# A change to a kernel

A Trainium2 kernel in Tile. Each change is traced through the code before it is run; then its result is given, and at the end why.

## The reference

~~~python
import numpy as np
import jax
import jax.numpy as jnp
def _softmax(x, axis=-1):
    return jax.nn.softmax(x, axis=axis)
def _gelu(x):
    return jax.nn.gelu(x, approximate=True)
def _silu(x):
    return jax.nn.silu(x)
def _sigmoid(x):
    return jax.nn.sigmoid(x)
def _layernorm(x, axis=-1, eps=1e-05):
    m = jnp.mean(x, axis=axis, keepdims=True)
    v = jnp.var(x, axis=axis, keepdims=True)
    return (x - m) / jnp.sqrt(v + eps)
def _scatter_add(tgt, idx, src, axis=0):
    return tgt.at[idx].add(src)
def _segment_sum(src, seg, n):
    return jax.ops.segment_sum(src, seg, n)
kernel_name = 'mk_prb_d1_jaxref_r8_c9dc63'
def setup_inputs(seed: int=0):
    np.random.seed(seed)
    _w = jnp.asarray
    def _L0_attn_setup():
        import jax, jax.numpy as jnp
        import numpy as np
        HEADS = 16
        SCALE = 8.0
        EPS = 1e-12
        def _l2norm(t):
            n = jnp.sqrt(jnp.sum(t * t, axis=-1, keepdims=True))
            return t / jnp.maximum(n, EPS)
        key = jax.random.key(seed)
        k0, k1, k2, k3, k4 = jax.random.split(key, 5)
        b, n, d = (1, 512, 128)
        w_scale = 1.0 / np.sqrt(d)
        return {'x': jax.random.normal(k0, (b, n, d), dtype=jnp.float32), 'Wq': jax.random.normal(k1, (d, d), dtype=jnp.float32) * w_scale, 'Wk': jax.random.normal(k2, (d, d), dtype=jnp.float32) * w_scale, 'Wv': jax.random.normal(k3, (d, d), dtype=jnp.float32) * w_scale, 'Wo': jax.random.normal(k4, (d, d), dtype=jnp.float32) * w_scale}
    _L0_attn_in = _L0_attn_setup()
    def _L0_ffn_setup():
        import jax, jax.numpy as jnp
        import numpy as np
        B, S, H, M, E, K = (4, 256, 128, 512, 8, 2)
        key = jax.random.key(seed)
        ks = jax.random.split(key, 6)
        x = jax.random.normal(ks[0], (B, S, H), dtype=jnp.float32)
        Wr = jax.random.normal(ks[1], (E, H), dtype=jnp.float32) * (1.0 / np.sqrt(H))
        W1 = jax.random.normal(ks[2], (E, M, H), dtype=jnp.float32) * np.sqrt(2.0 / (H + M))
        b1 = jax.random.normal(ks[3], (E, M), dtype=jnp.float32) * 1e-06
        W2 = jax.random.normal(ks[4], (E, H, M), dtype=jnp.float32) * np.sqrt(2.0 / (H + M))
        b2 = jax.random.normal(ks[5], (E, H), dtype=jnp.float32) * 1e-06
        return {'x': x, 'Wr': Wr, 'W1': W1, 'b1': b1, 'W2': W2, 'b2': b2}
    _L0_ffn_in = _L0_ffn_setup()
    _d = {'L0_attn_x': _L0_attn_in['x'], 'L0_attn_Wq': _L0_attn_in['Wq'], 'L0_attn_Wk': _L0_attn_in['Wk'], 'L0_attn_Wv': _L0_attn_in['Wv'], 'L0_attn_Wo': _L0_attn_in['Wo'], 'L0_ffn_Wr': _L0_ffn_in['Wr'], 'L0_ffn_W1': _L0_ffn_in['W1'], 'L0_ffn_b1': _L0_ffn_in['b1'], 'L0_ffn_W2': _L0_ffn_in['W2'], 'L0_ffn_b2': _L0_ffn_in['b2']}
    _x0 = _d['L0_attn_x']
    _d['L0_attn_x'] = jax.random.normal(jax.random.fold_in(jax.random.key(seed), 1), (16, 512, 128), dtype=_x0.dtype)
    del _x0
    return _d
def reference(L0_attn_x, L0_attn_Wq, L0_attn_Wk, L0_attn_Wv, L0_attn_Wo, L0_ffn_Wr, L0_ffn_W1, L0_ffn_b1, L0_ffn_W2, L0_ffn_b2):
    def _L0_attn_ref(x, Wq, Wk, Wv, Wo):
        import jax, jax.numpy as jnp
        import numpy as np
        HEADS = 16
        SCALE = 8.0
        EPS = 1e-12
        def _l2norm(t):
            n = jnp.sqrt(jnp.sum(t * t, axis=-1, keepdims=True))
            return t / jnp.maximum(n, EPS)
        b, n, d = x.shape
        h = HEADS
        dh = d // h
        def proj(W):
            y = jnp.einsum('bnd,df->bnf', x, W)
            return y.reshape(b, n, h, dh).transpose(0, 2, 1, 3)
        q, k, v = (proj(Wq), proj(Wk), proj(Wv))
        q = _l2norm(q)
        k = _l2norm(k)
        sim = jnp.einsum('bhid,bhjd->bhij', q, k) * SCALE
        mask_value = -jnp.finfo(sim.dtype).max
        causal = jnp.triu(jnp.ones((n, n), dtype=bool), 1)
        sim = jnp.where(causal, mask_value, sim)
        attn = jax.nn.softmax(sim, axis=-1)
        o = jnp.einsum('bhij,bhjd->bhid', attn, v)
        o = o.transpose(0, 2, 1, 3).reshape(b, n, d)
        return jnp.einsum('bnf,fd->bnd', o, Wo)
    def _L0_ffn_ref(x, Wr, W1, b1, W2, b2):
        import jax, jax.numpy as jnp
        import numpy as np
        B, S, H, M, E, K = (4, 256, 128, 512, 8, 2)
        logits = jnp.einsum('bsh,eh->bse', x, Wr)
        probs = jax.nn.softmax(logits, axis=-1)
        top_v, top_i = jax.lax.top_k(probs, K)
        top_v = top_v / jnp.sum(top_v, axis=-1, keepdims=True)
        out = jnp.zeros_like(x)
        for e in range(E):
            w_e = jnp.sum(jnp.where(top_i == e, top_v, 0.0), axis=-1)
            h = jnp.einsum('bsh,mh->bsm', x, W1[e]) + b1[e]
            h = jax.nn.gelu(h, approximate=False)
            y = jnp.einsum('bsm,hm->bsh', h, W2[e]) + b2[e]
            out = out + y * w_e[..., None]
        return out
    x = L0_attn_x
    xn = _layernorm(x, axis=-1)
    x = x + _L0_attn_ref(xn, L0_attn_Wq, L0_attn_Wk, L0_attn_Wv, L0_attn_Wo) + _L0_ffn_ref(xn, L0_ffn_Wr, L0_ffn_W1, L0_ffn_b1, L0_ffn_W2, L0_ffn_b2)
    return x
_drawn_inputs = setup_inputs
def setup_inputs(seed=0):
    import zlib
    import numpy as np
    out = dict(_drawn_inputs(seed))
    spreads = {}
    factors = {}
    for name, (base, spread) in spreads.items():
        noise = np.random.default_rng([zlib.crc32(name.encode()), seed]).standard_normal(out[name].shape)
        drawn = base * np.exp(spread * noise) if base else spread * noise
        out[name] = jnp.asarray(drawn.astype(out[name].dtype))
    for name, factor in factors.items():
        out[name] = (out[name] * factor).astype(out[name].dtype)
    return out
~~~

## The kernel

This version passes the check below. Parts that the changes do not touch are left out, as marked.

~~~python
# ... lines 1 to 4 stand in the diff
from concourse.bass import ts
from concourse.masks import make_identity
from concourse._compat import with_exitstack
F32 = mybir.dt.float32
I32 = mybir.dt.int32
AF = mybir.ActivationFunctionType
ALU = mybir.AluOpType
AX = mybir.AxisListType
PSUM = bass.MemoryType.PSUM
HEADS = 16
SCALE = 8.0
L2_EPS = 1e-12
LN_EPS = 1e-5
# ... lines 18 to 32 left out
):
    nc = tc.nc
    B, S, D = x.shape
    E = wrT.shape[1]
    M = w1T.shape[2]
    P = 128
    NC = S // P
    NM = M // P
    DH = D // HEADS
    VW = 12
    TB = 32
    NQKV = 3 * D
    NG = 4
    GB = 4
    LAG = 2
    PAIR = 5
    PER = NG // 2 * PAIR
    T = B * S
    NT = B * NC
    BT = 2 * P
    NB = 2 * T // BT + E - 1
    NR = 3
    NFILL = -(-NB * BT // (P * NR))
    SLOTS = NFILL * P * NR
    ROW = D + 4
    FIRST = B - 3
    AHEAD = (FIRST - 1) // 2
    const = ctx.enter_context(tc.tile_pool(name="const", bufs=1))
    keep = ctx.enter_context(tc.tile_pool(name="keep", bufs=1))
    x_sb = []
    def load_x(b):
        t = keep.tile([P, NC, D], F32, tag=f"x{b}", name=f"x{b}")
        nc.sync.dma_start(t, x[b].rearrange("(c p) d -> p c d", p=P))
        x_sb.append(t)
    wall = const.tile([P, NQKV], F32, name="wall")
    wr_sb = const.tile([P, 32], F32, name="wr_sb")
    wo_sb = const.tile([P, D], F32, name="wo_sb")
    b1_sb = const.tile([P, E, NM], F32, name="b1_sb")
    nc.vector.memset(wr_sb, 0.0)
    nc.scalar.dma_start(wr_sb[:, :E], wrT)
    for n, w in enumerate((wq, wk, wv)):
        nc.scalar.dma_start(wall[:, n * D : (n + 1) * D], w)
# ... lines 75 to 78 left out
    dram = ctx.enter_context(
        tc.tile_pool(name="dram", bufs=1, space=bass.MemoryType.DRAM)
    )
    slots = dram.tile([SLOTS, ROW], F32, name="slots")
    results = dram.tile([2 * T, D], F32, name="results")
    ident = const.tile([P, P], F32, name="ident")
    make_identity(nc, ident)
    hm4 = const.tile([P, NG, P // (NG * DH)], F32, name="hm4")
    nc.gpsimd.memset(hm4, 1.0)
    for sign, base in ((1, 0), (-1, DH - 1)):
        nc.gpsimd.affine_select(
            out=hm4,
            in_=hm4,
# ... lines 92 to 98 left out
    nc.vector.tensor_reduce(hmask, hm4, AX.X, ALU.add)
# ... lines 100 to 116 left out
    xnT2 = [
        keep.tile([P, 2, S], F32, tag=f"xnT{b}", name=f"xnT{b}") for b in range(0, B, 2)
    ]
    xnT = [xnT2[b // 2][:, b % 2] for b in range(B)]
    pos = keep.tile([P, 2, NT], I32, name="pos")
    bexp = keep.tile([P, NB], F32, name="bexp")
    bexp_i = keep.tile([P, NB], I32, name="bexp_i")
    bias1 = keep.tile([P, NB, NM], F32, name="bias1")
    pool = lambda name, bufs, **kw: ctx.enter_context(
        tc.tile_pool(name=name, bufs=bufs, **kw)
    )
    p1 = pool("p1", 1)
    p2 = pool("p2", 2)
    sm = pool("sm", 2)
    exp_p = pool("exp_p", 8)
    ps_sim = pool("ps_sim", 3, space=PSUM)
    ps_av = pool("ps_av", 1, space=PSUM)
    ps_m = pool("ps_m", 1, space=PSUM)
    av = ps_av.tile([P, S], F32, name="av")
    nc.vector.memset(av, 0.0)
    def misc(name):
        return ps_m.tile([P, 512], F32, tag="misc", name=name)
    vaugs = [
        p1.tile([P, NC, HEADS, VW], F32, tag=f"vaug{n}", name=f"vaug{n}") for n in range(2)
    ]
    rctx = ExitStack()
    rs = rctx.enter_context(tc.tile_pool(name="rs", bufs=1))
    rows_all = rs.tile([P, NT, ROW], F32, name="rows")
    rows = [rows_all[:, b * NC : (b + 1) * NC] for b in range(B)]
    lg = rs.tile([P, NT, E], F32, name="lg")
    wsel = rs.tile([P, 2, NT], F32, name="wsel")
    sels = [rs.tile([P, NT, E], F32, tag=f"sel{k}", name=f"sel{k}") for k in range(2)]
    st = rs.tile([P, NT, 6], F32, name="st")
    rstd = rs.tile([P, NT], F32, name="rstd")
    shift = rs.tile([P, NT], F32, name="shift")
    ones = rs.tile([P, P], F32, name="ones")
    upper = rs.tile([P, P], F32, name="upper")
    count_up = rs.tile([P, NB], I32, name="count_up")
    iota_b = rs.tile([P, NB], F32, name="iota_b")
    steps_bt = rs.tile([P, T // BT], F32, name="steps_bt")
    back_e = rs.tile([P, E], F32, name="back_e")
    def scratch(name, n):
        return rs.tile([P, NB * E], F32, tag="scratch", name=name, bufs=2)[:, :n]
    def stats(b):
        for c in range(NC):
            nc.vector.bn_stats(st[:, b * NC + c], x_sb[b][:, c])
    def newton(y, var, t, steps=3):
        for _ in range(steps):
            nc.vector.tensor_mul(t, y, y)
            nc.vector.tensor_mul(t, t, var)
            nc.vector.scalar_tensor_tensor(y, t, 1.5, y, ALU.add, ALU.mult)
    def guess(y, var):
        nc.vector.tensor_scalar(
            y.bitcast(I32), var.bitcast(I32), -0.5, float(0x5F3759DF), ALU.mult, ALU.add
        )
        nc.vector.tensor_single_scalar(var, var, -0.5, ALU.mult)
# ... lines 173 to 198 stand in the diff
            to, what = rows[b][:, c, :D], x_sb[b][:, c]
            by, less = rstd[:, i : i + 1], shift[:, i : i + 1]
            if engine is nc.scalar:
                nc.scalar.activation(to, what, AF.Identity, bias=less, scale=by)
            elif engine is nc.vector:
                nc.vector.tensor_scalar(to, what, by, less, ALU.mult, ALU.add)
            else:
                on_pool(nc.gpsimd.tensor_scalar, to, what, by, less, ALU.mult, ALU.add)
    def turn_x(b, bank, copy):
        for c in range(NC):
            nc.tensor.transpose(bank[:, ts(c, P)], rows[b][:, c, :D], ident)
        copy(xnT[b], bank)
    turned = {}
    def logits(b0):
        lt = misc(f"lt{b0}")
        for g in range(GB):
            nc.tensor.matmul(
                lt[32 * g : 32 * g + 32], wr_sb, xnT[b0 + g], start=True, stop=True
            )
        ltT = turned[b0] = scratch(f"ltT{b0}", S)
        nc.vector.tensor_copy(ltT, lt)
    def turn_logits(b0):
        ltT = turned.pop(b0)
        pt = misc(f"lg{b0}")
        for c in range(NC):
            nc.tensor.transpose(pt[:, ts(c, P)], ltT[:, ts(c, P)], ident)
        nc.vector.tensor_copy(
            lg[:, b0 * NC : (b0 + GB) * NC].rearrange("p (g c) e -> p c g e", g=GB),
            pt.rearrange("p (c g w) -> p c g w", g=GB, w=32)[:, :, :, :E],
        )
    def route():
        three = [P, NT, E]
        wide = lambda t: t.unsqueeze(2).to_broadcast(three)
        tops = [rs.tile([P, NT], F32, name=f"mx{k}") for k in range(2)]
        at = rs.tile([P, NT], F32, name="at")
        have = {}
        def per_expert(name):
            return scratch(name, NT * E).rearrange("p (n e) -> p n e", e=E)
        def best(k):
            seen = have["rest"] if k else lg
            nc.vector.tensor_reduce(tops[k], seen, AX.X, ALU.max)
            val = have["val"] = per_expert(f"val{k}")
            nc.vector.tensor_tensor(val, seen, wide(tops[k]), ALU.is_equal)
        def pick(k):
            val = have["val"]
            nc.vector.tensor_mul(val, val, back_e.unsqueeze(1).to_broadcast(three))
            nc.vector.tensor_reduce(at, val, AX.X, ALU.max)
        def mark(k):
            nc.vector.tensor_tensor(sels[k], have["val"], wide(at), ALU.is_equal)
            if not k:
                nc.vector.tensor_scalar(
                    rows_all[:, :, D + 1], at, -1.0, float(E), ALU.mult, ALU.add
                )
                rest = have["rest"] = per_expert("rest")
                nc.vector.scalar_tensor_tensor(
                    rest, sels[0], -3.0e38, lg, ALU.mult, ALU.add
                )
        def weights():
            pr = have["pr"] = per_expert("pr")
            nc.vector.tensor_sub(pr, lg, wide(tops[0]))
            nc.scalar.activation(pr, pr, AF.Exp)
            for k in range(2):
# ... lines 261 to 308 stand in the diff
            many = T // BT
            more = scratch("more", E * many).rearrange("p (e n) -> p e n", n=many)
            nblk, start, end = (new(n, [P, E]) for n in ("nblk", "start", "end"))
            nc.vector.tensor_tensor(
                more,
                have["tot"].unsqueeze(2).to_broadcast([P, E, many]),
                steps_bt.unsqueeze(1).to_broadcast([P, E, many]),
                ALU.is_gt,
            )
            nc.vector.tensor_reduce(nblk, more, AX.X, ALU.add)
            sq = new("sq", [P, E, E])
            nc.vector.tensor_mul(sq, tri, nblk.unsqueeze(1).to_broadcast([P, E, E]))
            nc.vector.tensor_reduce(start, sq, AX.X, ALU.add)
# ... lines 322 to 332 stand in the diff
            mine = per_expert(f"mine{k}")
            at = new("slot_k", [P, NT])
            nc.vector.tensor_mul(mine, have["slot"], sels[k])
            nc.vector.tensor_reduce(at, mine, AX.X, ALU.add)
            nc.vector.tensor_copy(pos[:, k], at)
            if k:
# ... lines 339 to 373 stand in the diff
        with ExitStack() as order:
            if issued[0] is not None:
                order.enter_context(tc.issue_after(issued[0].ins))
            if not sent:
                for dma in issued[1]:
                    order.enter_context(tc.issue_after(dma.ins))
            ins = op(*args, **kw)
        if sent:
            issued[1].append(ins)
# ... lines 383 to 385 left out
    def send(k, i):
        dma = on_pool(
# ... lines 388 to 390 left out
            rows[i // NC][:, i % NC],
# ... lines 392 to 395 left out
    def apart(ins, group):
        tc.declare_no_dep(ins.ins, group=group, reason="rows of their own")
# ... lines 398 to 400 left out
    for r in range(0, NG, 2):
        stages += [
            ((r, 0, 0),), ((r, 1, 0), (r, 3, W3)), ((r, 2, 0), (r + 1, 2, W2)),
            ((r + 1, 0, 0),), ((r + 1, 1, 0), (r + 1, 3, W3)),
        ]
        n = len(stages) - PAIR
        sums_of += [
            ((n, 0),), ((n + 1, 0), (n + 1, 1)), ((n + 2, 0),),
# ... lines 409 to 430 stand in the diff
            nc.scalar.copy(s["qkv"][:, c], pp[:, :NQKV])
        heads = lambda t: t.rearrange("p c (h d) -> p c h d", d=DH)
        def squares(c):
            if not c:
                s["qkn"] = p1.tile([P, NC, 2 * D], F32, tag="qkn", name=f"qkn{b}")
            qk = s["qkv"][:, c, : 2 * D]
            on_pool(nc.gpsimd.tensor_mul, s["qkn"][:, c], qk, qk)
        def values(c):
            on_pool(
                nc.gpsimd.tensor_copy,
                vaug[:, c : c + 2, :, 0:DH],
                heads(s["qkv"][:, c : c + 2, 2 * D : 3 * D]),
            )
        n = NC * 2 * HEADS
        def sums():
            s["ss"] = sm.tile([P, n], F32, tag="ss", name=f"ss{b}", bufs=1)
# ... lines 447 to 452 stand in the diff
            guess(s["rn"], s["ss"])
        def root_step():
            t = sm.tile([P, n], F32, tag="t", name=f"t{b}")
            newton(s["rn"], s["ss"], t, 1)
        def scale():
            nc.vector.tensor_mul(
                heads(s["qkn"]),
                heads(s["qkv"][:, :, : 2 * D]),
                s["rn"].rearrange("p (c h) -> p c h", c=NC).unsqueeze(3).to_broadcast(
                    [P, NC, 2 * HEADS, DH]
                ),
            )
        def turn_q():
            pt = misc(f"qt{b}")
            for c in range(NC):
# ... lines 468 to 475 stand in the diff
            nc.vector.tensor_copy(s["kr"], pt)
        def alone(r):
# ... lines 478 to 491 stand in the diff
        s = live[b]
        halves = [
            ps_sim.tile([P, 2, S], F32, tag="sim", name=f"sim{b}_{n}_{h}")
            for h in range(2)
        ]
        for r, j, col in stages[n]:
            for g in range(NG):
                group = slice(32 * g, 32 * g + 32)
                nc.tensor.matmul(
                    halves[g // 2][:, g % 2, col : col + (NC - j) * P],
# ... lines 502 to 507 left out
        cols = [col for _, _, col in stages[n]]
        step = (cols[-1] - cols[0] or S) // P
        for h, half in enumerate(halves):
            ex = exp_p.tile([P, 2, S], F32, tag="ex", name=f"ex{b}_{n}_{h}")
            nc.scalar.activation(ex, half, AF.Exp, scale=SCALE)
            exps.append(ex)
        diags = [
            ex.rearrange("p h (j q) -> p h j q", q=P)[:, :, ::step] for ex in exps
        ]
        if n % PAIR in (1, 4) and not router and b < FIRST:
            masks.append(diags)
        elif n % PAIR in (1, 4):
# ... lines 520 to 525 left out
        else:
            for diag in diags:
                one = len(cols) == 1
# ... lines 529 to 536 left out
    def mask(diags):
        for diag in diags:
            nc.vector.tensor_mul(
                diag, diag, causal.unsqueeze(1).unsqueeze(1).to_broadcast([P, 2, 2, P])
            )
    def weigh(b, n):
        s = live[b]
        last = n % PAIR in (2, 4)
        for i, (m, part) in enumerate(sums_of[n]):
            r, j, col = stages[m][part]
            for g in range(NG):
                nc.tensor.matmul(
                    av[32 * g : 32 * g + VW, j * P :],
                    s["vaug"][:, j, NG * g + r],
                    s[m][g // 2][:, g % 2, col : col + (NC - j) * P],
# ... lines 552 to 554 left out
        if last:
            if not r:
                s["mid"] = p1.tile([P, NG, S], F32, tag="mid", name=f"mid{b}")
            nc.vector.transpose(s["mid"][:, r], av)
    NB32 = S // TB
    def finish(b):
        t0 = PER * b + PER + LAG
        s = live[b]
        cols = lambda t: t.rearrange("p r (c v) -> p r c v", v=TB)
        def divide():
            s["den"] = sm.tile([P, NG, NB32], F32, tag="den", name=f"den{b}", bufs=1)
            nc.vector.reciprocal(s["den"], cols(s["mid"])[:, :, :, DH])
        def product():
            s["o"] = p1.tile([P, NB32, NG, DH], F32, tag="o", name=f"o{b}")
            nc.vector.tensor_mul(
                s["o"],
                cols(s["mid"])[:, :, :, :DH].rearrange("p r c d -> p c r d"),
                s["den"].rearrange("p r c -> p c r").unsqueeze(3).to_broadcast(
# ... lines 573 to 575 left out
        def turn():
            s["oT"] = p1.tile([P, S], F32, tag="turned", name=f"oT{b}")
            nc.vector.transpose(s["oT"], s["o"].rearrange("p c r d -> p (c r d)"))
        def wout():
            po = misc(f"po{b}")
            for c in range(NC):
                nc.tensor.matmul(
                    po[:, ts(c, P)], s["oT"][:, ts(c, P)], wo_sb, start=True, stop=True
                )
# ... lines 585 to 594 stand in the diff
        xg = ep["w_p"].tile([P, 2, ROW], F32, tag="xg", name=f"xg{i}")
        both = xnT2[i % AHEAD]
        w1, w2 = both[:, 0], both[:, 1].rearrange("p (m d) -> p m d", d=D)
        bb = ep["w_p"].tile([P, D], F32, tag="bb", name=f"bb{i}")
        nc.sync.dma_start(
            xg, slots[i * BT : (i + 1) * BT].rearrange("(c p) w -> p c w", p=P)
        )
        nc.sync.dma_start(w1, w1T[:, bass.ds(e, 1)].rearrange("p a m -> p (a m)"))
        nc.sync.dma_start(
            both[:, 1], w2T[:, bass.ds(e, 1)].rearrange("p a m d -> p (a m d)")
        )
        nc.sync.dma_start(bb, b2[bass.ds(e, 1)].to_broadcast([P, D]))
        return dict(xg=xg, w1=w1, w2=w2, bb=bb)
    def turn_rows(i, s):
        pt = misc(f"xgt{i}")
        for c in range(2):
            nc.tensor.transpose(pt[:, ts(c, P)], s["xg"][:, c, :D], ident)
        s["xgT"] = ep["g_p"].tile([P, BT], F32, tag="xgT", name=f"xgT{i}")
        nc.vector.tensor_copy(s["xgT"], pt[:, :BT])
        s["to"] = ep["y_p"].tile([P, 2], I32, tag="to", name=f"to{i}")
        nc.vector.scalar_tensor_tensor(
            s["to"], s["xg"][:, :, D + 1], bexp[:, i : i + 1], s["xg"][:, :, D],
            ALU.not_equal, ALU.add,
        )
        s["gate"] = ep["y_p"].tile([P, 2], F32, tag="gate", name=f"gate{i}")
        nc.vector.scalar_tensor_tensor(
            s["gate"], s["xg"][:, :, D + 1], bexp[:, i : i + 1], s["xg"][:, :, D + 3],
            ALU.not_equal, ALU.mult,
        )
        nc.vector.tensor_add(s["gate"], s["gate"], s["xg"][:, :, D + 2])
    def hidden(i, s):
        half = ps_sim.tile([P, 2, S], F32, tag="sim", name=f"ph{i}")
        ph = half.rearrange("p a (b s) -> p (a b) s", s=BT)
        for m in range(NM):
            nc.tensor.matmul(ph[:, m], s["w1"][:, ts(m, P)], s["xgT"], start=True, stop=True)
        s["gT"] = ep["g_p"].tile([P, NM, BT], F32, tag="gT", name=f"gT{i}")
        for m in range(NM):
            nc.scalar.activation(
                s["gT"][:, m], ph[:, m], AF.Gelu, bias=bias1[:, i, m : m + 1]
            )
    def mix(i, s):
        py = av.rearrange("p (c d) -> p c d", d=D)
        for c in range(2):
            for m in range(NM):
                nc.tensor.matmul(
                    py[:, c], s["gT"][:, m, ts(c, P)], s["w2"][:, m],
                    start=(m == 0), stop=(m == NM - 1),
                )
        y = ep["y_p"].tile([P, 2, D], F32, tag="y", name=f"y{i}")
        nc.vector.tensor_add(
            y, py[:, :2], s["bb"].unsqueeze(1).to_broadcast([P, 2, D])
        )
        nc.vector.tensor_mul(y, y, s["gate"].unsqueeze(2).to_broadcast([P, 2, D]))
        for c in range(2):
            apart(
                nc.gpsimd.indirect_dma_start(
# ... lines 651 to 654 left out
                    bounds_check=2 * T - 1,
# ... lines 656 to 660 left out
    def first_blocks():
        for name, bufs in (("w_p", AHEAD), ("g_p", 2), ("y_p", 6)):
            ep[name] = ctx.enter_context(tc.tile_pool(name=name, bufs=bufs))
        for i in range(AHEAD - 1):
            got.append(fetch(i))
        turn_rows(0, got[0])
    def experts():
        for i in range(NB):
            hidden(i, got[i])
            if i == NB - 1:
                scores(FIRST, 0)
                pending.append((FIRST, 0))
            else:
                turn_rows(i + 1, got[i + 1])
            if i < LAG:
                weigh(*pending.pop(0))
# ... lines 677 to 682 left out
            if n < NB:
                got.append(fetch(n))
        mix(NB - 1, got[NB - 1])
        late.extend((0, lambda n=n: combine(n)) for n in range(FIRST))
    brought = {}
    def bring(b):
        yt = ep["g_p"].tile([P, NC, 2, D], F32, tag="yt", name=f"yt{b}")
        nc.sync.dma_start(
            yt,
            results[2 * S * b : 2 * S * (b + 1)].rearrange(
# ... lines 693 to 696 left out
    def combine(b):
        if not brought:
            bring(b)
        if b + 1 < B:
            bring(b + 1)
        yt = brought.pop(b)
        for k in range(2):
            nc.vector.tensor_add(x_sb[b], x_sb[b], yt[:, :, k])
        nc.sync.dma_start(out[b].rearrange("(c p) d -> p c d", p=P), x_sb[b])
    ctx.enter_context(
        tc.manual_schedule(
            engines={
                mybir.EngineType.PE, mybir.EngineType.SP,
                mybir.EngineType.DVE, mybir.EngineType.Activation,
            }
        )
    )
    nc.gpsimd.memset(ones, 1.0)
    nc.gpsimd.affine_select(
        out=upper, in_=ones, compare_op=ALU.is_gt, fill=0.0, base=0,
# ... lines 717 to 723 stand in the diff
            channel_multiplier=per_partition,
        )
        nc.vector.tensor_copy(out, count_up[:, :n])
    fill = scratch("fill", NR * ROW).rearrange("p (r w) -> p r w", w=ROW)
    nc.gpsimd.memset(fill, 0.0)
    nc.gpsimd.memset(fill[:, :, D : D + 1], float(2 * T))
    for k in range(NFILL):
        nc.sync.dma_start(
            slots[k * P * NR : (k + 1) * P * NR].rearrange("(p r) w -> p r w", r=NR),
            fill,
        )
# ... lines 735 to 798 stand in the diff
        if b is not None:
            for _ in range(2 if t % PAIR == 1 or t % PER == 4 else 1):
                if sends:
                    sends.pop(0)()
            if (b, n) != (FIRST, 0):
                scores(b, n)
                pending.append((b, n))
        if side:
            side.pop(0)()
        for diags in due_masks:
            mask(diags)
# ... lines 810 to 826 stand in the diff
        finish(b)
        if b == FIRST:
            while sends:
                sends.pop(0)()
            rctx.close()
            for diags in masks:
                mask(diags)
# ... lines 834 to 836 left out
            late.sort(key=lambda x: x[0])
        for n in range(PER):
            stage(PER * b + n, b, n)
    t = PER * B
# ... lines 841 to 843 left out
    while plan or late:
        due(t)
        t += 1
def kernel(**inputs):
    import numpy as np
    import concourse.bacc as bacc
    from concourse.bass_utils import run_bass_kernel_spmd
    P = 128
# ... lines 852 to 854 left out
    E, M, D = w1.shape
    laid_out = {
# ... lines 857 to 861 left out
        "wrT": np.asarray(inputs["L0_ffn_Wr"]).T,
        "w1T": w1.transpose(2, 0, 1),
        "b1T": b1.reshape(E, M // P, P).transpose(2, 0, 1),
        "w2T": w2.reshape(E, D, M // P, P).transpose(3, 0, 2, 1),
# ... lines 866 to 868 left out
    arrays, args = {}, []
    for name, a in laid_out.items():
        a = np.ascontiguousarray(a)
        arrays[f"in_{name}_dram"] = a
        args.append(
            nc.dram_tensor(
# ... lines 875 to 878 left out
    args.append(nc.dram_tensor("out_0_dram", shape, F32, kind="ExternalOutput").ap())
    with tile.TileContext(nc) as tc:
        attention_moe_kernel(tc, *args)
    r = run_bass_kernel_spmd(nc, [arrays], core_ids=[0])
    return r.results[0]["out_0_dram"]
~~~

## The check

Each version is built for the chip and then run in the instruction-level simulator with its race detector on. The run must end, and the outputs must be finite and agree with the reference within bounds. A version can fail by a data race, a semaphore race, a deadlock, NaN or inf, wrong values, a read of memory that it has not written, or a refusal by the build. The simulator fills memory that was never written with NaN and refuses most reads of bytes that still belong to an earlier tile. Tile gives a tile its slot at its first write; tiles of one tag take their slots in the order in which the code first writes them, while other ready work may be reordered; a deadlock over slots is found when the kernel is built. The race detector takes semaphore waits and drains, with what follows from them, as order. Queue order serves between TensorE's matmuls and transposes, except in the row-tile case below; on another engine it does not order a compute instruction's write after an earlier compute instruction's read, whatever the distance. It also counts as data races, when nothing orders them, two engines on one PSUM bank and 32-partition quadrant, reads included; two matmuls from different row tiles of one tiling mode into one bank and quadrant; and two Pool instructions in which different Q7 cores both read or both write the same 16 partitions, the cores being counted from each operand's start partition. A wait on an engine's compute instruction covers its earlier compute instructions. Most reads of SBUF or PSUM bytes last written under another tensor's name are refused, padding included.

## Change 1, to the kernel above

~~~diff
--- before.py
+++ after.py
@@ -1,4 +1,5 @@
 from contextlib import ExitStack
+from types import SimpleNamespace
 import concourse.bass as bass
 import concourse.tile as tile
 from concourse import mybir
@@ -173,26 +174,34 @@
     def scales(b0, b1, root):
         cols = slice(b0 * NC, b1 * NC)
         n = (b1 - b0) * NC
-        dif = sm.tile([P, n], F32, tag="dif", name=f"dif{b0}")
-        var = sm.tile([P, n], F32, tag="var", name=f"var{b0}")
+        have = {}
         even, odd = st[:, cols, 1], st[:, cols, 4]
-        nc.vector.tensor_sub(dif, even, odd)
-        nc.vector.tensor_mul(var, dif, dif)
-        nc.vector.scalar_tensor_tensor(
-            var, var, D / 4.0, st[:, cols, 2], ALU.mult, ALU.add
-        )
-        nc.vector.tensor_add(var, var, st[:, cols, 5])
-        nc.vector.tensor_scalar(var, var, 1.0 / D, LN_EPS, ALU.mult, ALU.add)
-        if root:
-            nc.scalar.activation(var, var, AF.Sqrt)
-            nc.vector.reciprocal(rstd[:, cols], var)
-        else:
-            guess(rstd[:, cols], var)
-            newton(rstd[:, cols], var, dif)
-        nc.vector.tensor_add(dif, even, odd)
-        nc.vector.scalar_tensor_tensor(
-            shift[:, cols], dif, -0.5, rstd[:, cols], ALU.mult, ALU.mult
-        )
+        def variance():
+            dif = have["dif"] = sm.tile([P, n], F32, tag="dif", name=f"dif{b0}")
+            var = have["var"] = sm.tile([P, n], F32, tag="var", name=f"var{b0}")
+            nc.vector.tensor_sub(dif, even, odd)
+            nc.vector.tensor_mul(var, dif, dif)
+            nc.vector.scalar_tensor_tensor(
+                var, var, D / 4.0, st[:, cols, 2], ALU.mult, ALU.add
+            )
+            nc.vector.tensor_add(var, var, st[:, cols, 5])
+            nc.vector.tensor_scalar(var, var, 1.0 / D, LN_EPS, ALU.mult, ALU.add)
+            if root:
+                nc.scalar.activation(var, var, AF.Sqrt)
+        def first():
+            guess(rstd[:, cols], have["var"])
+            newton(rstd[:, cols], have["var"], have["dif"], 1)
+        def second():
+            newton(rstd[:, cols], have["var"], have["dif"], 2)
+        def shifts():
+            if root:
+                nc.vector.reciprocal(rstd[:, cols], have["var"])
+            dif = have["dif"]
+            nc.vector.tensor_add(dif, even, odd)
+            nc.vector.scalar_tensor_tensor(
+                shift[:, cols], dif, -0.5, rstd[:, cols], ALU.mult, ALU.mult
+            )
+        return [variance, shifts] if root else [variance, first, second, shifts]
     def normalise(b, engines):
         for c, engine in enumerate(engines):
             i = b * NC + c
@@ -261,48 +270,41 @@
                 nc.vector.tensor_sub(wsel[:, k], tops[k], tops[0])
             nc.scalar.activation(wsel, wsel, AF.Exp)
         def shares():
-            sums = rs.tile([P, NT], F32, name="sums")
+            sums = have["sums"] = rs.tile([P, NT], F32, name="sums")
             each = sums.unsqueeze(1).to_broadcast([P, 2, NT])
             nc.vector.tensor_reduce(sums, have["pr"], AX.X, ALU.add)
             nc.vector.reciprocal(sums, sums)
             nc.vector.tensor_mul(wsel, wsel, each)
+        def gates():
+            sums = have["sums"]
             nc.vector.tensor_add(sums, wsel[:, 0], wsel[:, 1])
             nc.vector.reciprocal(sums, sums)
             nc.vector.tensor_mul(rows_all[:, :, D + 2], wsel[:, 0], sums)
             nc.vector.tensor_sub(wsel[:, 1], wsel[:, 1], wsel[:, 0])
             nc.vector.tensor_mul(rows_all[:, :, D + 3], wsel[:, 1], sums)
         picks = [lambda f=f, k=k: f(k) for k in range(2) for f in (best, pick, mark)]
-        return picks + [weights, shares]
+        return picks + [weights, shares, gates]
     def place():
         have = {}
         def per_expert(name, n=NT):
             return scratch(name, n * E).rearrange("p (n e) -> p n e", e=E)
         def new(name, shape):
             return rs.tile(shape, F32, tag=name, name=name)
-        def count():
+        def taken():
             both = have["both"] = per_expert("both")
             nc.vector.tensor_add(both, sels[0], sels[1])
-            have["half"] = ps_sim.tile([P, 2, S], F32, tag="sim", name="before")
+        def count():
+            counted = misc("counted")
             cnt = have["cnt"] = new("cnt", [NT, E])
             for e in range(E):
                 nc.tensor.matmul(
-                    have["half"][:NT, 1, e : e + 1], both[:, :, e], ones[:, 0:1],
+                    counted[:NT, e : e + 1], have["both"][:, :, e], ones[:, 0:1],
                     start=True, stop=True,
                 )
-            nc.vector.tensor_copy(cnt, have["half"][:NT, 1, :E])
-        def before():
-            cnt = have["cnt"]
-            early = per_expert("early")[:NT]
-            nc.vector.tensor_mul(
-                early,
-                cnt.unsqueeze(1).to_broadcast([NT, NT, E]),
-                upper[:NT, :NT].unsqueeze(2).to_broadcast([NT, NT, E]),
-            )
+            nc.vector.tensor_copy(cnt, counted[:NT, :E])
+        def total():
             total = misc("total")
-            nc.tensor.matmul(total[:, :E], ones[:NT], cnt, start=True, stop=True)
-            out = have["half"][:, 0].rearrange("p (n e) -> p n e", e=E)
-            nc.tensor.matmul(out, upper, have["both"], start=True, stop=False)
-            nc.tensor.matmul(out, ones[:NT], early, start=False, stop=True)
+            nc.tensor.matmul(total[:, :E], ones[:NT], have["cnt"], start=True, stop=True)
             tot = have["tot"] = new("tot", [P, E])
             nc.vector.tensor_copy(tot, total[:, :E])
         def starts():
@@ -322,11 +324,20 @@
             nc.vector.tensor_add(end, start, nblk)
             nc.vector.tensor_single_scalar(start, start, float(BT), ALU.mult)
             have.update(start=start, end=end)
+        def earlier():
+            have["early"] = per_expert("early")[:NT]
+            nc.vector.tensor_mul(
+                have["early"],
+                have["cnt"].unsqueeze(1).to_broadcast([NT, NT, E]),
+                upper[:NT, :NT].unsqueeze(2).to_broadcast([NT, NT, E]),
+            )
         def slot():
+            ahead = misc("ahead").rearrange("p (n e) -> p n e", e=E)
+            nc.tensor.matmul(ahead, upper, have["both"], start=True, stop=False)
+            nc.tensor.matmul(ahead, ones[:NT], have["early"], start=False, stop=True)
             have["slot"] = per_expert("slot")
             nc.vector.tensor_add(
-                have["slot"],
-                have["half"][:, 0].rearrange("p (n e) -> p n e", e=E),
+                have["slot"], ahead,
                 have["start"].unsqueeze(1).to_broadcast([P, NT, E]),
             )
         def choose(k):
@@ -339,35 +350,39 @@
                 sends.extend(
                     lambda k=k, i=i: send(k, i) for i in range(NT) for k in range(2)
                 )
-        def owners():
-            past = per_expert("past", NB)
+        def ended():
+            past = have["past"] = per_expert("past", NB)
             nc.vector.tensor_tensor(
                 past,
                 iota_b.unsqueeze(2).to_broadcast([P, NB, E]),
                 have["end"].unsqueeze(1).to_broadcast([P, NB, E]),
                 ALU.is_ge,
             )
-            nc.vector.tensor_reduce(bexp, past, AX.X, ALU.add)
+        def owners():
+            nc.vector.tensor_reduce(bexp, have["past"], AX.X, ALU.add)
             nc.vector.tensor_scalar_min(bexp, bexp, float(E - 1))
             nc.vector.tensor_copy(bexp_i, bexp)
+        def own():
+            have["own"] = per_expert("own", NB)
+            nc.vector.tensor_tensor(
+                have["own"],
+                bexp.unsqueeze(2).to_broadcast([P, NB, E]),
+                iota_b[:, :E].unsqueeze(1).to_broadcast([P, NB, E]),
+                ALU.is_equal,
+            )
         def bias(m):
-            if not m:
-                have["own"] = per_expert("own", NB)
-                nc.vector.tensor_tensor(
-                    have["own"],
-                    bexp.unsqueeze(2).to_broadcast([P, NB, E]),
-                    iota_b[:, :E].unsqueeze(1).to_broadcast([P, NB, E]),
-                    ALU.is_equal,
-                )
-            part_m = per_expert(f"part_m{m}", NB)
+            have["part"] = per_expert(f"part_m{m}", NB)
             nc.vector.tensor_mul(
-                part_m, have["own"],
+                have["part"], have["own"],
                 b1_sb[:, :, m].unsqueeze(1).to_broadcast([P, NB, E]),
             )
-            nc.vector.tensor_reduce(bias1[:, :, m], part_m, AX.X, ALU.add)
-        return [count, before, starts, slot, lambda: choose(0), lambda: choose(1)], [
-            owners
-        ] + [lambda m=m: bias(m) for m in range(NM)]
+        def biased(m):
+            nc.vector.tensor_reduce(bias1[:, :, m], have["part"], AX.X, ALU.add)
+        return [
+            taken, count, total, starts, earlier, slot, lambda: choose(0), lambda: choose(1)
+        ], [ended, owners, own] + [
+            lambda f=f, m=m: f(m) for m in range(NM) for f in (bias, biased)
+        ]
     sends = []
     issued = [None, []]
     def on_pool(op, *args, sent=False, **kw):
@@ -409,22 +424,16 @@
             ((n + 3, 0), (n + 2, 1)), ((n + 4, 0), (n + 4, 1)),
         ]
     live, plan = {}, {}
-    PROJ = (-18, -17, -13, -11)
     def at_stage(t, step):
         plan.setdefault(t, []).append(step)
     def prep(b):
         t0 = PER * b
         s = live[b] = {}
         vaug = s["vaug"] = vaugs[b % 2]
-        def proj(c):
+        def proj(c, bank=misc):
             if not c:
                 s["qkv"] = p2.tile([P, NC, NQKV], F32, tag="qkv", name=f"qkv{b}")
-            if b:
-                pp = misc(f"proj{b}_{c}")
-            else:
-                if c % 2 == 0:
-                    s["pp"] = ps_sim.tile([P, 2, S], F32, tag="sim", name=f"proj{b}_{c}")
-                pp = s["pp"][:, c % 2]
+            pp = bank(f"proj{b}_{c}")
             nc.tensor.matmul(
                 pp[:, :NQKV], xnT[b][:, ts(c, P)], wall, start=True, stop=True
             )
@@ -447,6 +456,11 @@
             nc.vector.tensor_reduce(
                 s["ss"].rearrange("p (c h) -> p c h", c=NC), heads(s["qkn"]), AX.X, ALU.add
             )
+        def root_now():
+            s["rn"] = sm.tile([P, n], F32, tag="rn", name=f"rn{b}", bufs=1)
+            nc.vector.tensor_scalar_max(s["ss"], s["ss"], L2_EPS * L2_EPS)
+            nc.scalar.activation(s["ss"], s["ss"], AF.Sqrt)
+            nc.vector.reciprocal(s["rn"], s["ss"])
         def root_start():
             s["rn"] = sm.tile([P, n], F32, tag="rn", name=f"rn{b}", bufs=1)
             nc.vector.tensor_scalar_max(s["ss"], s["ss"], L2_EPS * L2_EPS)
@@ -468,8 +482,8 @@
                 nc.tensor.transpose(pt[:, ts(c, P)], s["qkn"][:, c, :D], ident)
             s["qT"] = p2.tile([P, S], F32, tag="qT", name=f"qT{b}")
             nc.vector.tensor_copy(s["qT"], pt)
-        def turn_k():
-            pt = misc(f"kt{b}")
+        def turn_k(bank=misc):
+            pt = bank(f"kt{b}")
             for c in range(NC):
                 nc.tensor.transpose(pt[:, ts(c, P)], s["qkn"][:, c, D:], ident)
             s["kr"] = p1.tile([P, S], F32, tag="turned", name=f"kr{b}")
@@ -478,14 +492,19 @@
             if not r:
                 s["kT"] = p2.tile([P, NG, S], F32, tag="kT", name=f"kT{b}")
             nc.vector.tensor_scalar_mul(s["kT"][:, r], s["kr"], hmask[:, r : r + 1])
-        for c, t in enumerate(PROJ):
-            at_stage(t0 + t, lambda c=c: proj(c))
-            at_stage(t0 + (-11, -11, -10, -9)[c], lambda c=c: squares(c))
+        if not b:
+            return SimpleNamespace(
+                proj=proj, squares=squares, values=values, sums=sums, root_now=root_now,
+                scale=scale, turn_q=turn_q, turn_k=turn_k, alone=alone,
+            )
         for t, step in (
-            (-8, lambda: values(0)), (-7, lambda: values(2)), (-8, sums),
-            (-7, root_start), (-7, root_step), (-6, root_step), (-6, root_step),
-            (-5, scale), (-4, turn_q), (-2, turn_k), (-2, lambda: alone(0)),
-            (-1, lambda: alone(1)), (1, lambda: alone(2)), (2, lambda: alone(3)),
+            (-18, lambda: proj(0)), (-17, lambda: proj(1)), (-14, lambda: proj(2)),
+            (-11, lambda: proj(3)), (-11, lambda: squares(0)), (-11, lambda: squares(1)),
+            (-10, lambda: squares(2)), (-9, lambda: squares(3)), (-8, lambda: values(0)),
+            (-7, lambda: values(2)), (-7, sums), (-7, root_start), (-7, root_step),
+            (-6, root_step), (-5, root_step), (-4, scale), (-3, turn_q), (-2, turn_k),
+            (-2, lambda: alone(0)), (-1, lambda: alone(1)), (0, lambda: alone(2)),
+            (1, lambda: alone(3)),
         ):
             at_stage(t0 + t, step)
     def scores(b, n):
@@ -585,10 +604,10 @@
             xb = x_sb[b].rearrange("p c d -> p (c d)")
             nc.vector.tensor_add(xb, po, xb)
             del live[b]
-        for n, step in ((-1, divide), (0, product), (1, turn), (3, wout)):
+        for n, step in ((-1, divide), (-1, product), (0, turn), (2, wout)):
             at_stage(t0 + n, step)
         if b >= FIRST:
-            late.append((t0 + 4, lambda: combine(b)))
+            late.append((t0 + 3, lambda: combine(b)))
     ep, late = {}, []
     def fetch(i):
         e = nc.sync.value_load(bexp_i[0:1, i : i + 1], min_val=0, max_val=E - 1)
@@ -717,7 +736,8 @@
         pattern=[[1, P]], channel_multiplier=-1,
     )
     stats(0)
-    scales(0, 1, True)
+    for step in scales(0, 1, True):
+        step()
     def counting(out, n, first, step, per_partition):
         nc.gpsimd.iota(
             count_up[:, :n], pattern=[[step, n]], base=first,
@@ -735,64 +755,76 @@
     for t in vaugs:
         nc.gpsimd.memset(t, 0.0)
         nc.gpsimd.memset(t[:, :, :, DH : DH + 1], 1.0)
-    for b in range(2):
-        prep(b)
-    def early(t):
-        for step in plan.pop(t, []):
-            step()
-    ACT, DVE, POOL = nc.scalar, nc.vector, nc.gpsimd
-    pair = lambda b: ps_sim.tile([P, 2, S], F32, tag="sim", name=f"xnt{b}")
-    two = pair(0)
+    ACT, POOL, DVE = nc.scalar, nc.gpsimd, nc.vector
+    SIM = lambda name: ps_sim.tile([P, 2, S], F32, tag="sim", name=name)[:, 0]
+    zero = prep(0)
     normalise(0, (ACT, ACT, DVE, DVE))
-    turn_x(0, two[:, 0], nc.scalar.copy)
-    for b in range(1, 8):
+    turn_x(0, SIM("xnt0"), nc.scalar.copy)
+    for b in range(1, 4):
         stats(b)
-    for t in range(-18, -10):
-        early(t)
-    scales(1, 8, True)
-    for t in range(-10, -8):
-        early(t)
-    for b in range(1, 4):
-        normalise(b, (ACT,) * NC)
-        if b == 2:
-            two = pair(2)
-        turn_x(b, two[:, b % 2], nc.scalar.copy)
-    for t in range(-8, -4):
-        early(t)
-    normalise(6, (POOL,) * NC)
-    normalise(7, (POOL,) * NC)
-    for t in range(-4, 0):
-        early(t)
-    normalise(4, (ACT,) * NC)
-    normalise(5, (ACT,) * NC)
-    counting(rows_all[:, :, D], NT, 0, 2 * P, 2)
-    counting(iota_b, NB, 0, 1, 0)
-    counting(steps_bt, T // BT, 0, BT, 0)
-    counting(back_e, E, E, -1, 0)
+    variance, shifts = scales(1, 4, True)
+    for c in range(NC):
+        zero.proj(c, SIM if c else misc)
+        zero.squares(c)
+        if c == 1:
+            variance()
+            stats(4)
+            shifts()
+    normalise(1, (ACT,) * NC)
+    turn_x(1, SIM("xnt1"), nc.scalar.copy)
+    for b in range(5, 8):
+        stats(b)
+    zero.values(0)
+    zero.values(2)
+    zero.sums()
+    zero.root_now()
+    variance, shifts = scales(4, 8, True)
+    variance()
+    normalise(2, (ACT,) * NC)
+    turn_x(2, SIM("xnt2"), nc.scalar.copy)
+    zero.scale()
+    shifts()
+    zero.turn_q()
+    zero.turn_k(SIM)
+    normalise(3, (ACT,) * NC)
+    nc.scalar.activation(hm4[:, 0, 0:1], hm4[:, 0, 0:1], AF.Exp)
+    zero.alone(0)
+    zero.alone(1)
+    turn_x(3, SIM("xnt3"), nc.scalar.copy)
+    for b in range(4, 8):
+        normalise(b, (POOL,) * NC)
+    at_stage(0, lambda: zero.alone(2))
+    at_stage(1, lambda: zero.alone(3))
+    def numbers():
+        counting(rows_all[:, :, D], NT, 0, 2 * P, 2)
+        counting(iota_b, NB, 0, 1, 0)
+        counting(steps_bt, T // BT, 0, BT, 0)
+        counting(back_e, E, E, -1, 0)
     def turn(b):
         turn_x(b, misc(f"xnt{b}"), nc.vector.tensor_copy)
     side = []
     for step, b in (
         (turn, 4), (turn, 5), (turn, 6), (turn, 7), (logits, 0), (turn_logits, 0),
-        (logits, 4), (turn, 8), (turn_logits, 4), (turn, 9), (turn, 10), (turn, 11),
-        (logits, 8), (turn, 12), (turn_logits, 8), (turn, 13), (turn, 14), (turn, 15),
+        (logits, 4), (turn_logits, 4), (turn, 8), (turn, 9), (turn, 10), (turn, 11),
+        (logits, 8), (turn_logits, 8), (turn, 12), (turn, 13), (turn, 14), (turn, 15),
         (logits, 12), (turn_logits, 12),
     ):
         side.append(lambda step=step, b=b: step(b))
-    mixed = (ACT, ACT, ACT, POOL)
-    for t, step, args in (
-        (0, stats, (8,)), (0, stats, (9,)), (1, stats, (10,)), (1, stats, (11,)),
-        (2, scales, (8, 12, False)), (3, normalise, (8, mixed)),
-        (4, normalise, (9, mixed)), (4, stats, (12,)), (5, normalise, (10, mixed)),
-        (5, stats, (13,)), (6, normalise, (11, mixed)), (6, stats, (14,)),
-        (7, stats, (15,)), (7, scales, (12, 16, False)), (8, normalise, (12, mixed)),
-        (9, normalise, (13, mixed)), (10, normalise, (14, mixed)),
-        (10, normalise, (15, mixed)),
-    ):
-        at_stage(t, lambda step=step, args=args: step(*args))
+    feed = [[lambda b=b: stats(b)] for b in range(8, 12)]
+    for b0 in (8, 12):
+        variance, first, second, shifts = scales(b0, b0 + 4, False)
+        feed += [[variance], [first], [second, shifts]]
+        for b in range(b0, b0 + 4):
+            part = [lambda b=b: normalise(b, (ACT, POOL, POOL, POOL))]
+            feed.append(part + ([lambda b=b: stats(b + 4)] if b0 == 8 else []))
+    for t, steps in enumerate(feed):
+        for step in steps:
+            at_stage(t, step)
+    at_stage(len(feed), numbers)
     (places, later) = place()
     router = route() + places
     pending, masks = [], []
+    SECOND = (0, 1, 5)
     def stage(t, b, n):
         due_masks = masks[:]
         del masks[:]
@@ -810,17 +842,21 @@
         if b is None or len(pending) > LAG:
             weigh(*pending.pop(0))
         due(t)
-        if side and t % PER in (0, 1, 4):
+        if side and t % PER in SECOND:
             side.pop(0)()
     def due(t):
         for step in plan.pop(t, []):
             step()
         if router and not side:
             router.pop(0)()
-        elif later and not router and not t % 3:
+        elif later and not router and t % PER in (3, 6, 8, 9):
             later.pop(0)()
         if late and late[0][0] <= t and t % 2:
             late.pop(0)[1]()
+    prep(1)
+    for t in range(-8, 0):
+        for step in plan.pop(t, []):
+            step()
     for b in range(B):
         if b + 2 < B:
             prep(b + 2)
~~~

### Trace

1. The hunks, in order.
   - Import: `SimpleNamespace` is added.
   - `scales` becomes a list of steps, with `dif` and `var` (pool `sm`, 2 slots per tag) held in `have`.
   - `shares` is split, and `gates` follows it.
   - `place` is split into `taken, count, total, starts, earlier, slot, choose, choose`. Counts and ranks move from a `sim` bank pair to the `misc` bank. `early` is now made after `more`, both in tag `scratch` (2 slots).
   - `owners` and `bias` are split.
   - `PROJ` goes, and `proj` and `turn_k` take a bank function.
   - `root_now` is new. `prep(0)` returns its steps, and the offsets of the other batches move.
   - `finish` runs earlier, and `late` moves to t0+3.
   - The prologue is rewritten: batches 0 to 3 are turned through `SIM`, and batches 4 to 7 are normalised on Pool.
   - `numbers` is deferred to stage `len(feed)`.
   - `side` is reordered and `feed` replaces the explicit table. `SECOND = (0, 1, 5)`, and `later` has a new gate.

2. Constants: B=16, S=512, NC=4, PER=10, NT=64, E=8, NM=4, NB=71, FIRST=13, AHEAD=6.

3. `scales`. For `root`, `variance` ends in Sqrt on `var`, and `shifts` takes the reciprocal into `rstd` before using it. Without root, `first` gives one Newton step and `second` two, three in all as before. `shifts` overwrites `dif`, which Newton has finished with. In the prologue, `scales(4, 8)` follows `scales(1, 4)`, so two slots suffice. `sm` has 2 slots per tag, and the later groups start after the earlier ones end. This closes.

4. `shares` and `gates`: `have["sums"]` is stored by the first and read by the second, in list order. This closes.

5. `place`, the two `scratch` slots. `both` takes one and lives until `slot`. `more` takes the other and ends at the reduction into `nblk`. `early` is the third tile. Would it need the slot of `both`? The unchanged `choose` shows how slots are given: `mine1` is written by the multiply that reads `slot`, while `mine0` was the tile between them. That passes only if a freed slot can be reused out of rotation. `early` can therefore take the slot of `more`. `slot` itself is written after both matmuls, when `both` and `early` are free. No more than two are live.

6. `count`: eight columns of `counted` in one bank, each with start and stop, and a single contraction each. A later start clears bits, not data, as the Trainium skill states on its PSUM page, so the earlier columns stand. `slot`: `ahead` is 64·8 = 512 fp32, exactly one bank, and the second matmul adds to the first. The VectorE add reads one PSUM operand. This closes.

7. `ended`, `owners`, `own`, `bias`, `biased`: `past` dies before `own`, and `own` plus one `part` are live. There are 3 + 8 = 11 steps. This closes as far as slots go.

8. `prep(0)`: the namespace covers proj, squares, values, sums, root_now, scale, turn_q, turn_k and alone. alone(0) and alone(1) are traced in the prologue, alone(2) and alone(3) at stages 0 and 1. `kr` comes from turn_k before alone. Batch 1 has steps at t = -8 to 9, and the loop over range(-8, 0) runs the negative ones. proj(0) of batch 1 at -8 reads `xnT[1]`, written by `turn_x(1, ...)` in the prologue. This closes.

9. `feed`, laid out by hand. Entries 0 to 3 are stats(8) to stats(11). Entry 4 is variance(8..11), 5 is first, 6 is second and shifts. Entry 7 is normalise(8) with stats(12), 8 is normalise(9), 9 is normalise(10), 10 is normalise(11). Entries 11 to 13 are the scales of 12..15, and 14 to 17 are normalise(12) to normalise(15). So `len(feed)` is 18, and `numbers` sits at stage 18.

10. `side` has 20 entries: 0-3 turn 4-7, 4 logits 0, 5 turn_logits 0, 6 logits 4, 7 turn_logits 4, 8-11 turn 8-11, 12 logits 8, 13 turn_logits 8, 14-17 turn 12-15, 18 logits 12, 19 turn_logits 12. A stage pops one at `if side: side.pop(0)()`, ahead of `due(t)`, and a second after it when `t % PER in SECOND`.
   - t=0: entries 0, 1. t=1: 2, 3. t=2: 4. t=3: 5. t=4: 6.
   - t=5: 7, then 8 after due(5). t=6: 9. t=7: 10. t=8: 11. t=9: 12.
   - t=10: 13, 14. t=11: 15, 16. t=12: 17. t=13: 18. t=14: 19.

11. Does each turn follow its normalise? Entry 8 is turn(8), issued at t=5. It executes `nc.tensor.transpose(bank[:, ts(c, P)], rows[b][:, c, :D], ident)`. The only writer of `rows[8][:, :, :D]` is normalise(8), issued by due(7). Turn(9) is at t=6 against normalise at 8, turn(10) at 7 against 9, turn(11) at 8 against 10, and turn(15) at 12 against 17. `rows_all` is a fresh tile of pool `rs`, and no printed line fills it as a whole. The old table had normalise(8) at t=3 and turn(8) as the second pop of t=4, so it was ordered. Tile derives dependencies from the traced order, so a write traced later waits for the read instead of feeding it. The transpose reads unwritten bytes. The finding stands on every schedule.

12. Do the constants precede the router? `side` is empty after the first pop of t=14, so due(14) runs `best(0)` and due(15) runs `pick(0)`. That step multiplies by `back_e.unsqueeze(1)`. `back_e` gets its only write in `numbers`, at due(18). Here the whole tile is read three stages before its first write, and a tile has its slot only from its first write. This read has no valid source either. mark(0) at t=16 does not write `back_e`, so it does not repair this. `steps_bt` is read in `starts`, router entry 12, at t=26, after 18, and is fine. `iota_b` is later still. Column D is written at 18, before the sends are filled.

13. `later`: the router's 17 entries run t=14 to 30, then eleven steps at four per ten stages end before t=130, where `rctx.close()` stands. This closes.

14. `finish`: divide and product both at t0-1 come in list order, then turn at t0, wout at t0+2 and combine from t0+3, after wout. This closes.

15. Weighing. Two certain faults of one kind were found: `back_e` read at stage 15 with its first write at 18, and rows 8 to 15 transposed before normalisation. The whole-tile read may already be met while the kernel is built. The partial one would be met in simulation, where NaN in the unwritten rows is another possible face of the same fault. The forecast is a failure by a read of memory never written, with NaN as the nearest alternative.

Verdict before the run: it reads memory that it has not written, or goes out of bounds (chance of passing: 3 in 100).

### Result

The version produced NaN or inf.

~~~text
NonfiniteError: xnt8_646 has 65536 nan elements, 100%
~~~

## Why change 1 failed

Another version passed the same check. Against the failing version (the hunks that bear on the fault; 4 others are left out):

~~~diff
--- before.py
+++ after.py
@@ -803,14 +807,15 @@
     def turn(b):
         turn_x(b, misc(f"xnt{b}"), nc.vector.tensor_copy)
     side = []
-    for step, b in (
-        (turn, 4), (turn, 5), (turn, 6), (turn, 7), (logits, 0), (turn_logits, 0),
-        (logits, 4), (turn_logits, 4), (turn, 8), (turn, 9), (turn, 10), (turn, 11),
-        (logits, 8), (turn_logits, 8), (turn, 12), (turn, 13), (turn, 14), (turn, 15),
-        (logits, 12), (turn_logits, 12),
+    for t, step, b in (
+        (0, turn, 4), (0, turn, 5), (0, turn, 6), (0, turn, 7), (0, logits, 0),
+        (0, turn_logits, 0), (0, logits, 4), (6, turn, 8), (0, turn_logits, 4),
+        (7, turn, 9), (8, turn, 10), (9, turn, 11), (0, logits, 8), (0, turn_logits, 8),
+        (13, turn, 12), (14, turn, 13), (15, turn, 14), (16, turn, 15), (0, logits, 12),
+        (0, turn_logits, 12),
     ):
-        side.append(lambda step=step, b=b: step(b))
-    feed = [[lambda b=b: stats(b)] for b in range(8, 12)]
+        side.append((t, lambda step=step, b=b: step(b)))
+    feed = [[lambda b=b: stats(b), lambda b=b: stats(b + 1)] for b in range(8, 12, 2)]
     for b0 in (8, 12):
         variance, first, second, shifts = scales(b0, b0 + 4, False)
         feed += [[variance], [first], [second, shifts]]
@@ -824,7 +829,6 @@
     (places, later) = place()
     router = route() + places
     pending, masks = [], []
-    SECOND = (0, 1, 5)
     def stage(t, b, n):
         due_masks = masks[:]
         del masks[:]
@@ -835,15 +839,17 @@
             if (b, n) != (FIRST, 0):
                 scores(b, n)
                 pending.append((b, n))
-        if side:
-            side.pop(0)()
+        beside(t)
         for diags in due_masks:
             mask(diags)
         if b is None or len(pending) > LAG:
             weigh(*pending.pop(0))
         due(t)
-        if side and t % PER in SECOND:
-            side.pop(0)()
+        if t > 1 and t % PER in (0, 1, 5):
+            beside(t)
+    def beside(t):
+        if side and side[0][0] <= t:
+            side.pop(0)[1]()
     def due(t):
         for step in plan.pop(t, []):
             step()
~~~

`xnt8` is the bank that `turn_x(b, misc(f"xnt{b}"), nc.vector.tensor_copy)` fills from `rows[b][:, c, :D]`.

`side` pops two entries at t=0, 1, 5, 10 and 11, because `t % PER in SECOND`, and otherwise one. `(turn, 8)`, index 8, is the second pop of t=5. The only writer of those columns is `normalise(8)`, entry 7 of `feed`, after four stats entries and three scales entries. The transposes are traced two stages before their data, so the later write waits for the read. The four transposes carry never-written SBUF into 128·512 = 65536 elements, all NaN.

The deciding rule is the check's text (unwritten memory is NaN), together with the printed order.

The repair pairs the stats, which puts `normalise(8)` at 5. It gates `(6, turn, 8)` through `if side and side[0][0] <= t`, and drops the second pop at t=0 and 1. Turns 8 to 11 run at 6, 8, 9, 10 against normalises at 5 to 8. Turns 12 to 15 run at 13 to 16 against 12 to 15. This is a cure.

On a chip, stale bytes would enter `xnT[8]`, then q, k, v and the router logits: wrong results (not run).

The second fault is gone too: `numbers` moves to 16, and `side` empties at 18, so `pick(0)` reads `back_e` at 19.

The trace in hindsight. Step 11 decided it: "Entry 8 is turn(8), issued at t=5" against normalise(8) at 7. Both recount correctly, as do all turns in step 10 and the 18 entries in step 9.

Step 8 is false at "Batch 1 has steps at t = -8 to 9". With t0=10, `(1, lambda: alone(3))` lands at 11.

Step 15 put a refused read first and NaN as "the nearest alternative". The message shows NaN.

Its guess that the `back_e` read "may already be met while the kernel is built" is settled: the program reached the simulator. The `back_e` fault of step 12 stands in the code (read at 15, written at 18), but this run does not show it.

Step 5 leaned on reuse of freed slots out of rotation. The printed hunks of the passing version do not touch those `scratch` lines, and the program reached the simulator, so they gave no deadlock over slots, which is found when the kernel is built.

To carry over. When queues popped per stage replace an explicit timetable, write out the stage of each producer and each consumer from both queues, for every batch and for constants such as `back_e`. Check that each first write is traced before its first read.
